# A change to a kernel

A Trainium2 kernel in raw Bass. Each change is traced through the code before it is run; then its result is given, and at the end why.

## The inputs

From the reference program:

~~~python
kernel_name = 'mk_seq_preln_d2_jaxref_r4_0e266a'
~~~

The reference program's inputs, by name, type and shape:

~~~text
L0_attn_x: float32 [1, 4096, 256]
L0_attn_Wk: float32 [64, 256]
L0_attn_Wv: float32 [64, 256]
L0_attn_Wq: float32 [64, 256]
L0_attn_fast_alpha: float32 []
L0_attn_slow_alpha: float32 []
L0_attn_nm_w1: float32 [128, 64]
L0_attn_nm_b1: float32 [128]
L0_attn_nm_w2: float32 [64, 128]
L0_attn_nm_b2: float32 [64]
L0_attn_ir_w1: float32 [64, 256]
L0_attn_ir_b1: float32 [64]
L0_attn_ir_w2: float32 [1, 64]
L0_attn_ir_b2: float32 [1]
L0_attn_pw: float32 [3, 256]
L0_attn_Wo: float32 [256, 64]
L0_attn_norm_w: float32 [64]
L0_ffn_w_router: float32 [256, 8]
L0_ffn_w1: float32 [8, 256, 1024]
L0_ffn_b1: float32 [8, 1024]
L0_ffn_w2: float32 [8, 1024, 256]
L0_ffn_b2: float32 [8, 256]
L1_attn_time_decay: float32 [256]
L1_attn_time_first: float32 [256]
L1_attn_W_tm: float32 [256, 768]
L1_attn_g1: float32 [256]
L1_attn_b1: float32 [256]
L1_attn_tmk: float32 [1, 1, 256]
L1_attn_tmv: float32 [1, 1, 256]
L1_attn_tmr: float32 [1, 1, 256]
L1_attn_W_cm: float32 [256, 1024]
L1_attn_W_cp: float32 [1024, 256]
L1_attn_g2: float32 [256]
L1_attn_b2: float32 [256]
L1_attn_cmk: float32 [1, 1, 256]
L1_attn_cmr: float32 [1, 1, 256]
L1_ffn_w1_w: float32 [1024, 256]
L1_ffn_w1_s: float32 [1024]
L1_ffn_w2_w: float32 [1024, 256]
L1_ffn_w2_s: float32 [1024]
L1_ffn_h1_w: float32 [1024, 1024]
L1_ffn_h1_s: float32 [1024]
L1_ffn_h2_w: float32 [1024, 1024]
L1_ffn_h2_s: float32 [1024]
L1_ffn_w3_w: float32 [256, 1024]
L1_ffn_w3_s: float32 [256]
~~~

## The kernel

This version passes the check below. Parts that the changes do not touch are left out, as marked.

~~~python
import math
import concourse.bass as bass
from concourse import mybir
from contextlib import ExitStack
S, D, DS, HID, NE = 4096, 256, 64, 1024, 8
CH = 128
NC = S // CH
KT = D // 128
BT = 512
NB = S // BT
CPB = BT // CH
PJ = 3 * DS + 3
LOGIT = 0.8472978603872034
SQUARES = 5
LEVELS = SQUARES + 3
# ... lines 16 to 51 left out
def build(nc, A):
# ... lines 53 to 56 left out
    with ctx:
# ... lines 58 to 147 left out
        X = st2f[:, 1024:2048].rearrange("p (a b c d n) -> p a b c d n", a=2, b=2, c=2, d=2)
# ... lines 149 to 181 left out
        B = [bank(f"bank{i}") for i in range(8)]
# ... lines 183 to 200 left out
        ap_ps, ap_rdy = sem1("LX_in_psum"), sem1("X_ready")
# ... lines 202 to 354 left out
        def _(dve):
# ... lines 356 to 420 left out
            def key_sums(b):
                dve.wait_ge(kq2_rdy, b + 1)
                V.tensor_reduce(small[:, RK, blk(b)], big[:, 0:CPB, :], AX.X, ALU.add)
                V.tensor_reduce(small[:, RQ, blk(b)], big[:, CPB:2 * CPB, :], AX.X, ALU.add).then_inc(kq2_out, 1)
                dve.wait_ge(pj_out, 2 * b + 2)
                go(V.tensor_tensor(big[:, 2 * CPB:3 * CPB, :], PR[:, blk(b), pj(0)], PR[:, blk(b), pj(2 * DS)], ALU.mult))
                go(V.tensor_reduce(small[:, QKD, blk(b)], big[:, 2 * CPB:3 * CPB, :], AX.X, ALU.add))
# ... lines 428 to 432 left out
                dve.wait_ge(us_out, cs.stop // CPB)
                V.tensor_tensor(small[:, RKU, cs], small[:, RK, cs], small[:, US, cs], ALU.mult)
                V.tensor_scalar(small[:, UB, cs], small[:, US, cs], beta[:, 1:2], None, ALU.mult).then_inc(nk_rdy, 1)
            def share_differences():
                go(V.tensor_tensor(small[:, T2, :], PR[:, :, PJ - 3], PR[:, :, PJ - 2], ALU.max))
                go(V.tensor_tensor(small[:, T2, :], small[:, T2, :], PR[:, :, PJ - 1], ALU.max))
                for n in range(3):
                    last = V.tensor_tensor(small[:, P0 + n, :], PR[:, :, PJ - 3 + n], small[:, T2, :], ALU.subtract)
                last.then_inc(sq_rdy, 1)
            def token_weights():
                key_norms(slice(EARLY, NC), 6)
                dve.wait_ge(sq_done, 7)
                go(V.tensor_tensor(small[:, T2, :], small[:, P0, :], small[:, P1, :], ALU.add))
                go(V.tensor_tensor(small[:, T2, :], small[:, T2, :], small[:, P2, :], ALU.add))
                go(V.reciprocal(small[:, T3, :], small[:, T2, :]))
                for n in range(3):
                    last = V.tensor_tensor(small[:, P0 + n, :], small[:, P0 + n, :], small[:, T3, :], ALU.mult)
                go(last)
                go(V.tensor_tensor(small[:, QKD, :], small[:, QKD, :], small[:, RK, :], ALU.mult))
                go(V.tensor_tensor(small[:, QKD, :], small[:, QKD, :], small[:, RQ, :], ALU.mult))
                for m in range(2):
                    V.tensor_scalar(small[:, T0 + 2 * m, :], small[:, P0 + m, :], scal[:, m:m + 1], None, ALU.mult)
                    last = V.tensor_tensor(small[:, T1 + 2 * m, :], small[:, P0 + m, :], small[:, QKD, :], ALU.mult)
                go(last)
            for i in range(NB):
                if i == 0:
                    deviations(groups[2], 3)
                if i == 2:
                    deviations(groups[3], 4)
                if i + 2 < NB:
                    z_rows(i + 2)
                if i == NB - 2:
                    key_norms(slice(0, EARLY), 5)
                if i >= 1:
                    neuron_rows(i - 1)
                projected(i, 0)
                if i >= 1:
                    importance(i - 1)
                projected(i, 1)
                if i == 0:
                    dve.wait_ge(ld_v, 16)
                    go(V.tensor_scalar(woN[:, :], woT, normw, None, ALU.mult))
                    V.memset(GR[:, :, :, :], 0.0)
                    V.memset(nsT[DS:2 * DS, :, :], 0.0)
                    go(V.memset(state[:, :, :], 0.0))
                if i < 2:
                    for b in (4 + 2 * i, 5 + 2 * i):
                        ln_stats(blk(b))
                if i == 1:
                    variances_of(groups[3])
                if 1 <= i < NB - 1:
                    key_sums(i - 1)
                if i == EARLY // CPB:
                    dve.sem_inc(sq_rdy, 1)
            dve.sem_inc(f_rdy, 1)
            dve.sem_inc(pp_rdy, 1)
            for h in range(2):
                for m in range(2):
                    go(V.tensor_copy(twin[half[h], m, :], ident[half[h], half[h]]))
            def masks(t, p, j, bk=4):
                c = t * 2 + j
                dve.wait_ge(g_ps, c + 1)
                gram = B[bk][:, 0:256].rearrange("p (m o n) -> p m o n", m=2, o=1)
                for h in range(2):
                    V.tensor_tensor(pair(p, j, 0)[half[h]], gram[half[h], :, :, half[h]].broadcast_to([DS, 2, 2, DS]),
                                    maskL[half[h], :, :, half[h]], ALU.mult)
                V.tensor_tensor(corner(p, j)[half[1]], gram[half[1], :, 0, half[0]], maskL[half[1], :, 0, half[0]], ALU.mult)
                qk = B[bk][:, 256:384].rearrange("p (o n) -> p o n", o=1)
                V.tensor_tensor(QM[:, p, j, :, :], qk.broadcast_to([128, 2, 128]), maskQ[:, :, :],
                                ALU.mult).then_inc(l_rdy, 1)
            def apply(t, p, n):
                for j in range(2):
                    inv = inverse(p, j)
                    x_ = X[:, p, j, :, :, :].rearrange("p a m d -> p (a m d)")
                    if n == 0:
                        dve.wait_ge(l_rdy, t * 2 + (j + 1))
                        V.tensor_tensor(inv, twin, pair(p, j, 0)[:, :, 1, :], ALU.subtract).then_inc(ap_rdy, 1)
                        continue
                    dve.wait_ge(ap_ps, t * (2 * (LEVELS - 1)) + (2 * (n - 1) + j + 1))
                    if n <= SQUARES:
# ... lines 513 to 519 stand in the diff
                c = t * 2 + j
                dve.wait_ge(w_ps, c + 1)
                V.tensor_tensor(Wb[:, j, :].rearrange("p (m n) -> p m n", m=2), X[:, p, j, 0, :, :],
                                B[6][:, 256:384].rearrange("p (m n) -> p m n", m=2), ALU.subtract).then_inc(w_rdy, 1)
            def next_state(t, j):
                c = t * 2 + j
                dve.wait_ge(pp_ps, c + 1)
                for m in range(2):
                    last = V.scalar_tensor_tensor(state[half[m], m, :], state[half[m], m, :], alC[half[m], m:m + 1],
                                                  B[6][half[m], 384 + m * DS:384 + (m + 1) * DS], ALU.mult, ALU.add)
                last.then_inc(f_rdy, 1)
            def partial_outputs(t, j):
                c = t * 2 + j
                k_, v_ = PR[:, c, pj(0)], PR[:, c, pj(DS)]
                by = lambda s_: small[:, s_, c:c + 1]
                from_fast, from_slow = B[6][:, 0:DS], B[6][:, DS:2 * DS]
                V.tensor_scalar(k_, from_fast, by(T0), None, ALU.mult).then_inc(po_st, 1)
                V.scalar_tensor_tensor(v_, from_fast, -0.5, v_, ALU.mult, ALU.add).then_inc(po_st, 1)
                dve.wait_ge(po_st, c * 5 + 1)
                V.scalar_tensor_tensor(k_, from_slow, by(T2), k_, ALU.mult, ALU.add).then_inc(po_st, 1)
                dve.wait_ge(po_st, c * 5 + 2)
                V.scalar_tensor_tensor(v_, from_slow, -0.5, v_, ALU.mult, ALU.add).then_inc(pp_rdy, 1)
            def rest_of_outputs(t, j):
                c = t * 2 + j
                k_ = PR[:, c, pj(0)]
                by = lambda s_: small[:, s_, c:c + 1]
                dve.wait_ge(po_st, c * 5 + 3)
                V.scalar_tensor_tensor(k_, Wb[:, j, 0:DS], by(T1), k_, ALU.mult, ALU.add).then_inc(po_st, 1)
                dve.wait_ge(po_st, c * 5 + 4)
                V.scalar_tensor_tensor(k_, Wb[:, j, DS:2 * DS], by(T3), k_, ALU.mult, ALU.add).then_inc(po_st, 1)
                dve.wait_ge(f_rdy, c + 2)
            def new_state(t, j):
                next_state(t, j)
                partial_outputs(t, j)
                rest_of_outputs(t, j)
            def fold_words(t, j):
                c = t * 2 + j
                dve.wait_ge(ck_ld[j], t * 16 + 16)
                dve.wait_ge(ck_st, c + 2)
                V.tensor_tensor(lowb[:, :], lowb[:, :], ckb[:, j, :], ALU.bitwise_or).then_inc(ck_st, 1)
            def neuron_gates(b):
                dve.wait_ge(vq_rdy, b + 1)
                go(V.tensor_reduce(small[:, UN, blk(b)], vsq, AX.X, ALU.add))
                V.tensor_scalar(small[:, NG_, blk(b)], small[:, UN, blk(b)], 1.0 / (1.0 + 1e-6), LOGIT, ALU.mult,
                                ALU.is_gt).then_inc(ng_rdy, 1)
            def neuron_steps(b):
                dve.wait_ge(gc_rdy, b + 1)
                go(V.scalar_tensor_tensor(bN, B[bank_of(b, "gate")][0:DS, :], 0.1, NU[:, b * BT:(b + 1) * BT], ALU.mult, ALU.mult))
            def neurons(b):
                q = b % 2
                first = 0.0 if b == 0 else nsT[0:DS, 1 - q, BT - 1:BT]
                V.tensor_tensor_scan(nsT[0:DS, q, :], aN, bN, first, ALU.mult, ALU.add).then_inc(ns_rdy, 1)
                dve.wait_ge(ns_rdy, b + 1)
            def outputs(b):
                dve.wait_ge(po_st, 5 * CPB * (b + 1))
                dve.wait_ge(nst_ps, b + 1)
                if b >= 1:
                    dve.wait_ge(ot_ps, b)
                for j in range(CPB):
                    c = b * CPB + j
                    last = V.scalar_tensor_tensor(ot[:, j, :], B[bank_of(b, "back")][:, j * CH:j * CH + DS], small[:, P2, c:c + 1],
                                                  PR[:, c, pj(0)], ALU.mult, ALU.add)
                last.then_inc(o_rdy, 1)
            def mean_squares(b):
                dve.wait_ge(os_rdy, b + 1)
                go(V.tensor_reduce(small[:, RO, blk(b)], ts, AX.X, ALU.add))
                V.tensor_scalar(small[:, RO, blk(b)], small[:, RO, blk(b)], 1.0 / DS, 1e-6, ALU.mult,
                                ALU.add).then_inc(ro_rdy, 1)
            def out_scale(b):
                dve.wait_ge(ro_d, b + 1)
                go(V.reciprocal(small[:, RO, blk(b)], small[:, RO, blk(b)]))
            def residual(b, h):
                dve.wait_ge(wo_ps, 2 * b + h + 1)
                for n in range(2):
                    c = b * CPB + 2 * n + h
                    last = V.scalar_tensor_tensor(x_tok[:, c, :], B[bank_of(b, "out")[h]][:, n * D:(n + 1) * D],
                                                  small[:, RO, c:c + 1], x_tok[:, c, :], ALU.mult, ALU.add)
                last.then_inc(x1_rdy, 1)
            def stats(b):
                dve.wait_ge(x1_rdy, 2 * b + 2)
# ... lines 600 to 618 left out
            def choose(b, n):
                src, m_ = ((LG[:, blk(b), :], M1), (lg2[:, :, :], M2))[n]
                which = (Z1[:, blk(b), WHO], small[:, UN, blk(b)])[n]
                go(V.tensor_reduce(small[:, m_, blk(b)], src, AX.X, ALU.max))
                if n == 1:
                    V.tensor_tensor(ge[:, GS], small[:, M2, blk(b)], small[:, M1, blk(b)], ALU.subtract).then_inc(ge_rdy, 1)
                go(V.tensor_tensor(pick[:, :, :], src, bc(small[:, m_, blk(b)]), ALU.is_equal))
                go(V.scalar_tensor_tensor(pick[:, :, :], pick[:, :, :], -64.0, iota8[:, :, :], ALU.mult, ALU.add))
                go(V.tensor_reduce(which, pick[:, :, :], AX.X, ALU.min))
                go(V.tensor_tensor(OH[:, blk(b), n, :], pick[:, :, :], bc(which), ALU.is_equal))
                if n == 0:
                    V.tensor_tensor(three(ge[:, GA]), src, bc(small[:, M1, blk(b)]), ALU.subtract)
                    go(V.scalar_tensor_tensor(lg2[:, :, :], OH[:, blk(b), 0, :], -3e38, LG[:, blk(b), :], ALU.mult, ALU.add))
                else:
                    go(V.tensor_tensor(mask[:, :, :], OH[:, blk(b), 0, :], OH[:, blk(b), 1, :], ALU.add))
                    for c in range(CPB - 1):
                        go(V.tensor_tensor(seen[:, b % 2, c + 1, :], seen[:, b % 2, c, :], mask[:, c, :], ALU.add))
                    V.tensor_tensor(seen[:, (b + 1) % 2, 0, :], seen[:, b % 2, CPB - 1, :], mask[:, CPB - 1, :],
                                    ALU.add).then_inc(rk_rdy, 1)
                    dve.wait_ge(rk_rdy, b + 1)
            GA, GS, GD, GF = slice(0, CPB * NE), *(slice(CPB * (NE + n), CPB * (NE + n + 1)) for n in range(3))
            def gates(b):
                dve.wait_ge(ge_d, b + 1)
                go(V.tensor_reduce(ge[:, GD], three(ge[:, GA]), AX.X, ALU.add))
                go(V.reciprocal(ge[:, GF], ge[:, GD]))
                go(V.tensor_tensor(Z1[:, blk(b), GL], ge[:, GF], ge[:, GS], ALU.mult))
                go(V.tensor_tensor(Z1[:, blk(b), DG], ge[:, GF], Z1[:, blk(b), GL], ALU.subtract))
            def take_ranks(b):
                dve.wait_ge(rk_ps, b + 1)
                rank = B[bank_of(b, "ranks")][:, 64:64 + CPB * NE].rearrange("p (c o e) -> p c o e", o=1, e=NE).broadcast_to([128, CPB, 2, NE])
                V.tensor_tensor(rkoh[:, :, :, :], OH[:, blk(b), :, :], rank, ALU.mult).then_inc(rk_tk, 1)
            def places(b):
                dve.wait_ge(rk_tk, b + 1)
                go(V.tensor_reduce(SF[:, blk(b), :], rkoh[:, :, :, :], AX.X, ALU.add))
                V.tensor_copy(slotz[:, blk(b), :], SF[:, blk(b), :]).then_inc(sl_rdy, 1)
            def at(u, parity, lag, stage, *args):
                b = block_of(u, parity, lag)
                if b is not None:
                    stage(b, *args)
            def turn(u):
                t, p, deltas, head, tail = u, u % 2, u < TURNS, u + 1 < TURNS, 1 <= u <= TURNS
                if deltas:
                    apply(t, p, 0)
                    fold_words(t, 0)
                at(u, 0, 6, take_logits)
                at(u, 0, 6, choose, 0)
                at(u, 1, 7, gates)
                at(u, 1, 7, take_ranks)
                if u == 0:
                    key_sums(LAST - 1)
                    neuron_rows(LAST)
                if deltas:
                    apply(t, p, 1)
                if u == 0:
                    importance(LAST)
                    key_sums(LAST)
                    dve.sem_inc(sq_rdy, 1)
                if tail:
                    rows_w(t - 1, 1 - p, 0)
                at(u, 0, 4, out_scale)
                at(u, 0, 6, choose, 1)
                at(u, 1, 3, neuron_steps)
                at(u, 1, 5, norm)
                if deltas:
                    apply(t, p, 2)
                if u == 0:
                    share_differences()
                if tail:
                    next_state(t - 1, 0)
                    partial_outputs(t - 1, 0)
                if deltas:
                    apply(t, p, 3)
                if head:
                    masks(t + 1, 1 - p, 0)
                if tail:
                    rest_of_outputs(t - 1, 0)
                at(u, 0, 4, residual, 0)
                at(u, 1, 3, neurons)
                at(u, 1, 7, places)
                if deltas:
                    apply(t, p, 4)
                if tail:
                    rows_w(t - 1, 1 - p, 1)
                at(u, 0, 4, residual, 1)
                at(u, 1, 3, outputs)
                if deltas:
# ... lines 705 to 712 stand in the diff
                if head:
                    masks(t + 1, 1 - p, 1)
                if u == 0:
                    token_weights()
# ... lines 717 to 723 stand in the diff
                    fold_words(t, 1)
                at(u, 0, 2, neuron_gates)
                at(u, 0, 4, stats)
                at(u, 0, 4, variances)
                at(u, 1, 3, mean_squares)
            go(V.tensor_scalar(seen[:, 0, 0, :], iota8[:, 0, :], float(S // 128), None, ALU.mult))
            for j in range(2):
                masks(0, 0, j, first_bank[j])
            for u in range(TURNS):
                turn(u)
            t, b5, b6, b7 = TURNS - 1, LAST - 2, LAST - 1, LAST
            take_logits(b5)
            choose(b5, 0)
            rows_w(t, t % 2, 0)
            out_scale(b6)
            new_state(t, 0)
            rows_w(t, t % 2, 1)
            choose(b5, 1)
            new_state(t, 1)
            neuron_gates(b7)
            residual(b6, 0)
            residual(b6, 1)
            neuron_steps(b7)
            neurons(b7)
            stats(b6)
            outputs(b7)
            take_ranks(b5)
            variances(b6)
            mean_squares(b7)
            norm(b6)
            gates(b5)
            places(b5)
            out_scale(b7)
            residual(b7, 0)
            residual(b7, 1)
            stats(b7)
            variances(b7)
            norm(b7)
            take_logits(b6)
            choose(b6, 0)
            choose(b6, 1)
            gates(b6)
            take_ranks(b6)
            places(b6)
            take_logits(b7)
            choose(b7, 0)
            choose(b7, 1)
            gates(b7)
            take_ranks(b7)
            places(b7)
            dve.wait_ge(rk_ps, NB + 1)
            go(V.scalar_tensor_tensor(cnt8[:, 0, :], iota8[:, 0, :], -float(S), B[7][:, 0:NE], ALU.mult, ALU.add))
            wide = cnt8[:, 0, :].rearrange("p (e o) -> p e o", o=1).broadcast_to([128, NE, S // TT])
            go(V.tensor_tensor(over[:, :, :], wide,
                               thr[:, :].rearrange("p (o t) -> p o t", o=1).broadcast_to([128, NE, S // TT]), ALU.is_gt))
            go(V.tensor_reduce(cnt8[:, 3, :], over[:, :, :], AX.X, ALU.add))
            go(V.tensor_scalar(cnt8[:, 3, :], cnt8[:, 3, :], float(MIN_TILES), None, ALU.max))
            go(V.tensor_tensor_scan(cnt8[:, 2, :], one_m[:, 0:NE], cnt8[:, 3, :], 0.0, ALU.mult, ALU.add))
            V.memset(tiles0[:, 0:1], 0)
            V.tensor_copy(own0[:, :], cnt8[0:1, 3, :])
            V.tensor_copy(tiles0[0:1, 1:NE + 1], cnt8[0:1, 2, :])
        @block.scalar
        def _(act):
            A_ = nc.scalar
            act.dma_start(scal[:, :], A["scalars"].rearrange("(o n) -> o n", o=1).broadcast_to([128, 3])).then_inc(ld_s, 16)
            act.dma_start(wvi[:, :, :], A["wvi"].rearrange("p (k n) -> p k n", k=KT)).then_inc(ld_w, 16)
            act.dma_start(sw[:, :], A["small_weights"]).then_inc(ld_v, 16)
            act.dma_start(wcat[:, :, :], A["wcat"].rearrange("p (k n) -> p k n", k=KT)).then_inc(ld_c, 16)
            def roots(n, cs):
                act.wait_ge(sq_rdy, n)
                A_.activation(small[:, T0, cs], small[:, T0, cs], ACT.Sqrt).then_inc(sq_done, 1)
            def key_roots(n, cs):
                act.wait_ge(sq_rdy, n)
                A_.activation(small[:, RK, cs], small[:, RK, cs], ACT.Sqrt)
                A_.activation(small[:, RQ, cs], small[:, RQ, cs], ACT.Sqrt).then_inc(sq_done, 1)
            def z_columns(b):
                act.wait_ge(zp_ps, b + 1)
                for k in range(KT):
                    last = A_.activation(zT[:, b % 2, k, :], B[k][:, :], ACT.Copy)
                last.then_inc(zT_rdy, 1)
            def v_columns(b):
                act.wait_ge(vi_ps, b + 1)
                A_.activation(vgT[0:DS, :], B[2][0:DS, :], ACT.Copy).then_inc(vT_rdy, 1)
            def importance_hidden(b):
                act.wait_ge(pj_ps, 2 * b + 1)
                A_.activation(vgT[DS:2 * DS, :], B[2][DS:2 * DS, :], ACT.Gelu, bias=b_ir1[DS:2 * DS, :]).then_inc(gT_rdy, 1)
            def neuron_hidden(b):
                act.wait_ge(hd_ps, b + 1)
                A_.activation(hT[:, :], B[6][:, :], ACT.Gelu, bias=b_nm1[:, :]).then_inc(hd_rdy, 1)
            def blk(b):
                return slice(b * CPB, (b + 1) * CPB)
            def key_squares(b):
                act.wait_ge(pj_out, 2 * b + 2)
                if b >= 1:
                    act.wait_ge(kq2_out, b)
                A_.activation(big[:, 0:CPB, :], PR[:, blk(b), pj(0)], ACT.Square)
                A_.activation(big[:, CPB:2 * CPB, :], PR[:, blk(b), pj(2 * DS)], ACT.Square).then_inc(kq2_rdy, 1)
            def prepare(t, p, j):
                c = t * 2 + j
                if t >= 2:
                    act.wait_ge(kqt_ps, c - 3)
                    act.wait_ge(x_rdy, c - 3)
                act.wait_ge(nk_rdy, 1 if c < EARLY else 2)
                by = lambda s_: small[:, s_, c:c + 1]
                A_.activation(KQ[:, p, j, 0, :], PR[:, c, pj(0)], ACT.Copy, scale=by(RK))
                A_.activation(KQ[:, p, j, 2:4, :], PR[:, c, pj(2 * DS)].rearrange("p (o d) -> p o d", o=1).broadcast_to([128, 2, DS]),
                              ACT.Copy, scale=by(RQ))
                A_.activation(KQ[:, p, j, 1, :], PR[:, c, pj(0)], ACT.Copy, scale=by(RKU)).then_inc(kq_rdy, 1)
            def right_side(t, p, j):
                c = t * 2 + j
                if t >= 2:
                    act.wait_ge(pp_ps, c - 3)
                act.wait_ge(kq_rdy, c + 1)
                for m in range(2):
                    A_.activation(KR[:, p, j, m, :], KQ[:, p, j, m, :], ACT.Copy, scale=rev[:, m:m + 1])
                    A_.activation(X[:, p, j, 1, m, :], KQ[:, p, j, m, :], ACT.Copy, scale=blam[:, m:m + 1])
                A_.activation(X[:, p, j, 0, 0, :], PR[:, c, pj(DS)], ACT.Copy, scale=beta[:, 0:1])
                A_.activation(X[:, p, j, 0, 1, :], PR[:, c, pj(DS)], ACT.Copy, scale=small[:, UB, c:c + 1]).then_inc(x_rdy, 1)
            def transposed(t, p, j, bk=4):
                c = t * 2 + j
                act.wait_ge(kqt_ps, c + 1)
                if t >= 2:
                    act.wait_ge(lq_rdy, c - 3)
                kqt = B[bk][:, 0:384].rearrange("p (a n) -> p a n", a=3)
                A_.activation(KQT[:, p, j, 0:3:2, :], kqt[:, 0:3:2, :], ACT.Copy)
                A_.activation(GR[half[0], j, 0:3:2, :], kqt[half[0], 0:3:2, :], ACT.Copy)
                A_.activation(GR[half[1], j, 1, :], kqt[half[1], 0, :], ACT.Copy).then_inc(kqt_rdy, 1)
            def square(t, p, n):
                for j in range(2):
                    act.wait_ge(sq_ps, t * (2 * SQUARES + 2) + (2 * n + j + 1))
                    if n == 1:
                        act.wait_ge(ap_rdy, t * (2 * LEVELS) + (j + 1))
                    src = B[j][:, 0:256].rearrange("p (m f n) -> p m f n", m=2, f=2)
                    to = pair(p, j, (n + 1) % 2)
                    if n < SQUARES - 1:
                        A_.activation(to, src, ACT.Copy).then_inc(sq_cp, 1)
                    else:
                        A_.activation(to[:, :, 0, :], src[:, :, 0, :], ACT.Copy).then_inc(sq_cp, 1)
            def corner_products(t, p):
                for j in range(2):
# ... lines 864 to 869 stand in the diff
                              ACT.Copy).then_inc(yt_rdy, 1)
            def v_squares(b):
                act.wait_ge(pp_rdy, b * CPB + (CPB + 1))
                A_.activation(vsq, PR[:, blk(b), pj(DS)], ACT.Square).then_inc(vq_rdy, 1)
            def decays(b):
                act.wait_ge(gc_ps, b + 1)
                if b >= 1:
                    act.wait_ge(ns_rdy, b)
                A_.activation(aN, B[bank_of(b, "gate")][0:DS, :], ACT.Copy, bias=1.0, scale=-0.1).then_inc(gc_rdy, 1)
            def o_squares(b):
                act.wait_ge(o_rdy, b + 1)
                A_.activation(ts, ot, ACT.Square).then_inc(os_rdy, 1)
            def out_root(b):
                act.wait_ge(ro_rdy, b + 1)
                A_.activation(small[:, RO, blk(b)], small[:, RO, blk(b)], ACT.Sqrt).then_inc(ro_d, 1)
            def out_columns(b):
                act.wait_ge(ot_ps, b + 1)
                if b >= 1:
                    act.wait_ge(wo_ps, 2 * b)
                A_.activation(oT2, B[bank_of(b, "o")][:, 0:256].rearrange("p (q n) -> p q n", q=2), ACT.Copy).then_inc(oT_rdy, 1)
            def gate_exponentials(b):
                act.wait_ge(ge_rdy, b + 1)
                n = CPB * (NE + 1)
                A_.activation(ge[:, 0:n], ge[:, 0:n], ACT.Exp).then_inc(ge_d, 1)
            def norm_root(b):
                act.wait_ge(ve_rdy, b + 1)
                A_.activation(small[:, VE, blk(b)], small[:, VE, blk(b)], ACT.Sqrt).then_inc(ve_d, 1)
            def rows(b, h):
                act.wait_ge(nm_rdy, b + 1)
                for c in range(b * CPB + 2 * h, b * CPB + 2 * h + 2):
                    last = A_.activation(Z1[:, c, 0:D], x_tok[:, c, :], ACT.Identity, bias=small[:, NM, c:c + 1],
                                         scale=small[:, RST1, c:c + 1])
                last.then_inc(z1_rdy, 1)
            def columns(b, k):
                act.wait_ge(z1_ps, 2 * b + k + 1)
                if b >= 1 and k == 0:
                    act.wait_ge(lg_ps, b)
                A_.activation(zT[:, 0, k, :], B[bank_of(b, "z")[k]][:, :], ACT.Copy).then_inc(z1T_rdy, 1)
            def at(u, parity, lag, stage, *args):
                b = block_of(u, parity, lag)
                if b is not None:
                    stage(b, *args)
            def turn(u):
                t, p, deltas, head, tail = u, u % 2, u < TURNS, u + 1 < TURNS, 1 <= u <= TURNS
                if deltas:
                    square(t, p, 0)
                if u == 0:
                    key_squares(LAST - 1)
                if tail:
                    yt(t - 1)
                at(u, 0, 4, out_root)
                at(u, 1, 5, norm_root)
                if deltas:
                    square(t, p, 1)
                if u == 0:
                    key_squares(LAST)
                if head:
                    transposed(t + 1, 1 - p, 0)
                at(u, 1, 3, decays)
                at(u, 0, 4, out_columns)
                if deltas:
                    square(t, p, 2)
                    right_side(t, p, 0)
                at(u, 1, 5, rows, 0)
                if u == 0:
                    key_roots(6, slice(EARLY, NC))
                if deltas:
                    square(t, p, 3)
                    right_side(t, p, 1)
                at(u, 1, 5, rows, 1)
                at(u, 0, 6, gate_exponentials)
                if u == 0:
                    act.wait_ge(sq_rdy, 7)
                    A_.activation(small[:, P0:P0 + 3, :], small[:, P0:P0 + 3, :], ACT.Exp).then_inc(sq_done, 1)
                if deltas:
                    square(t, p, 4)
                if head:
                    transposed(t + 1, 1 - p, 1)
                at(u, 1, 5, columns, 0)
                if t + 2 < TURNS:
# ... lines 950 to 1010 left out
        def _(pe):
# ... lines 1012 to 1084 left out
            def level(t, p, n):
                for j in range(2):
# ... lines 1087 to 1090 left out
                    elif n == LEVELS - 1:
# ... lines 1092 to 1102 left out
                    if n == 0:
                        continue
                    pe.wait_ge(ap_rdy, t * (2 * LEVELS) + (2 * (n - 1) + j + 1))
# ... lines 1106 to 1109 left out
                    elif n < LEVELS - 1:
# ... lines 1111 to 1115 left out
                        for m in range(2):
                            for h in half:
                                last = T.matmul(out[h, :, m, :], inv[h, m, :], X[h, p, j, :, m, :], start=True, stop=True)
                    else:
                        for m in range(2):
                            last = T.matmul(out[half[1], :, m, :], corner_inverse(p, j)[half[0], m, :], X[half[0], p, j, :, m, :],
                                            start=True, stop=True)
                    last.then_inc(ap_ps, 1)
            def y_transposes(t, p):
                pe.wait_ge(ap_rdy, (t + 1) * (2 * LEVELS))
                pe.wait_ge(pp_rdy, t * 2 + 1)
                for j in range(2):
                    last = T.transpose(B[6][:, j * 128:(j + 1) * 128], X[:, p, j, 1, :, :].rearrange("p m d -> p (m d)"), I_)
# ... lines 1129 to 1206 left out
            def turn(u):
                t, p, deltas, head, tail = u, u % 2, u < TURNS, u + 1 < TURNS, 1 <= u <= TURNS
                for n in range(LEVELS):
# ... lines 1210 to 2278 left out
        def _(dve):
# ... lines 2280 to 2358 left out
            go(V.tensor_reduce(flw[:, 0:1], lowb[:, :], AX.X, ALU.max))
            go(V.tensor_copy(flg[:, 0:1], flw[:, 0:1]))
            dve.wait_ge(lows_rdy, 2 * NB)
            go(V.tensor_reduce(flg[:, 1:2], lows[:, :, 0], AX.X, ALU.add))
# ... lines 2363 to 2551 left out
        class Layer:
            def __init__(self, n, into, spare):
# ... lines 2554 to 2560 left out
                X = 4 * (n % 2)
                self.X, self.Y = X, 4 - X
# ... lines 2563 to 2647 left out
        def _(dve):
# ... lines 2649 to 2692 left out
            def sums(lay, what, m):
                step = (1, 3, 4, 5, 6)[what]
                bank = B[(lay.X if step % 2 == 0 else lay.Y) + m][:, :]
# ... lines 2696 to 2797 left out
        def _(act):
# ... lines 2799 to 2842 left out
            def first_copy(lay, m):
# ... lines 2844 to 2846 left out
                A_.activation(U2[:, m, :], B[lay.X + m][:, :], ACT.Copy).then_inc(p1_rdy, 1)
            def gelu(lay, what, m):
# ... lines 2849 to 2851 left out
                if what == G_11:
                    act.wait_ge(prod, read(lay.use + 2) - 3 + m)
                    act.wait_ge(t_rdy, summed_tokens(lay.n, T_1, 1))
                    src = B[lay.X + m][:, :]
# ... lines 2856 to 2935 left out
        def _(pe):
# ... lines 2937 to 2945 left out
            def blocks(exact):
# ... lines 2947 to 2962 left out
                def hidden(lay):
# ... lines 2964 to 2995 left out
                    for step in range(7):
# ... lines 2997 to 3003 left out
                        for m in range(4):
                            free(step, m)
                            bank = B[(lay.X if step % 2 == 0 else lay.Y) + m][:, :]
# ... lines 3007 to 3098 left out
~~~

## The check

Each version is built for the chip and then run in the instruction-level simulator with its race detector on. The run must end, and the outputs must be finite and agree with the reference within bounds. A version can fail by a data race, a semaphore race, a deadlock, NaN or inf, wrong values, a read of memory that it has not written, or a refusal by the build. The simulator fills memory that was never written with NaN and refuses most reads of bytes that still belong to an earlier tile.

## Change 1, to the kernel above

~~~diff
--- before.py
+++ after.py
@@ -513,7 +513,7 @@
                         V.tensor_tensor(inv, inv, B[2 + j][:, 0:128].rearrange("p (m n) -> p m n", m=2),
                                         ALU.add).then_inc(ap_rdy, 1)
                     elif n < LEVELS - 1:
-                        V.tensor_copy(x_, B[2 + j][:, 0:256]).then_inc(ap_rdy, 1)
+                        continue
                     else:
                         V.tensor_tensor(x_[half[1]], x_[half[1]], B[2 + j][half[1], 0:256], ALU.subtract).then_inc(ap_rdy, 1)
             def rows_w(t, p, j):
@@ -705,8 +705,8 @@
                     apply(t, p, 5)
                 if tail:
                     next_state(t - 1, 1)
+                    partial_outputs(t - 1, 1)
                     if not head:
-                        partial_outputs(t - 1, 1)
                         rest_of_outputs(t - 1, 1)
                 if deltas:
                     apply(t, p, 6)
@@ -717,7 +717,6 @@
                 if deltas:
                     apply(t, p, 7)
                 if tail and head:
-                    partial_outputs(t - 1, 1)
                     rest_of_outputs(t - 1, 1)
                 if deltas:
                     dve.wait_ge(ap_rdy, (t + 1) * (2 * LEVELS))
@@ -864,6 +863,9 @@
                     act.wait_ge(sq_ps, t * (2 * SQUARES + 2) + (2 * SQUARES + j + 1))
                     A_.activation(corner_inverse(p, j)[half[0]], B[j][half[0], 0:128].rearrange("p (m n) -> p m n", m=2),
                                   ACT.Copy).then_inc(sq_cp, 1)
+                    act.wait_ge(ap_ps, t * (2 * (LEVELS - 1)) + (2 * (LEVELS - 3) + j + 1))
+                    A_.activation(X[:, p, j, :, :, :].rearrange("p a m d -> p (a m d)"), B[2 + j][:, 0:256],
+                                  ACT.Copy).then_inc(ap_rdy, 1)
             def yt(t):
                 act.wait_ge(yt_ps, t + 1)
                 A_.activation(YT[:, :, :], B[6][:, 0:256].rearrange("p (j n) -> p j n", j=2),
~~~

### Trace

1. The diff, hunk by hunk.
 - DVE `apply`: at n = 6 the copy of `B[2 + j][:, 0:256]` into X and its `ap_rdy` increment give way to `continue`. The `ap_ps` wait stays.
 - DVE `turn`: `partial_outputs(t - 1, 1)` now runs right after `next_state(t - 1, 1)` whether or not `head` holds. The later call is dropped. It touches `B[6]`, PR, `po_st`, `pp_rdy`.
 - ACT `corner_products`: for each j, a wait on `ap_ps`, an activation Copy from `B[2 + j]` to X, and an `ap_rdy` increment.

2. Counts. LEVELS = 8, SQUARES = 5. `ap_ps` rises 14 per t, since PE skips n = 0. The old wait at n = 6 was `t*14 + 2*5 + j+1`. The new ACT wait has `2 * (LEVELS - 3)` = 10, so it is 11 and 12 at t = 0, the same values. `ap_rdy` per t was 16, all from DVE. It is now 14 from DVE (n = 0..5 and 7) and 2 from ACT, again 16. At t = 0 `wait_ge(ap_rdy, (t + 1) * (2 * LEVELS))` wants 16, at t = 7 it wants 128. Totals agree.

3. Legality of the new copy. ScalarE may read PSUM and write SBUF. Source is 256 columns, half a bank when fp32. The destination is `X[:, p, j, :, :, :]` flattened, a*m*d = 256, the same view as `x_`. The write to X follows PE's level 6 reads of X[j] through `ap_ps` 11 or 12, and the bank is written before that count. Both are sound.

4. Moved `partial_outputs`. Do the `po_st` counts keep their meaning? For a chunk c it adds three, with waits `c*5+1` and `c*5+2`. `rest_of_outputs` waits `c*5+3`, `c*5+4` and adds two. Only apply(6), or apply(6) and apply(7), now stands between them, and neither touches `po_st`. At u = 1, c = 1: starts at 5, waits 6, 7, 8, 9, ends 10. At the last tail turn inside the loop the order is likewise partial then rest. `next_state` already waited `pp_ps` >= c+1. The inputs `small[T0]` and `small[T2]` come from `token_weights` at u = 0. The move only advances `pp_rdy`; nothing printed is harmed.

5. The two writers of `ap_rdy`. Which increments can meet each PE wait `t*16 + 2*(n-1) + j+1`? Up to level 5, waits up to 10 are fed by DVE alone, if ACT has not begun. Level 6, j = 0 waits 11 (DVE n = 5, j = 0). Its matmuls raise `ap_ps` to 11, and ACT's j = 0 copy needs exactly that. ACT could then bring `ap_rdy` to 12 before DVE's n = 5, j = 1 does. Whether it can depends on where PE issues the corner product that ACT awaits with `sq_ps` 11. Lines 1087 to 1090, 1092 to 1102 and 1111 to 1115 are left out, so this place remains open.

6. Level 7, at t = 0. PE j = 0 waits `ap_rdy` >= 13: twelve from DVE plus ACT's j = 0. It multiplies and raises `ap_ps` to 13. DVE apply(7), j = 0, waits `ap_ps` >= 13, subtracts on `x_[half[1]]`, and increments `ap_rdy`. PE j = 1 waits `ap_rdy` >= 14, which should mean that X[j = 1] has been copied. Two increments can supply it: ACT's j = 1 copy, and DVE's subtraction for j = 0 (13 + 1 = 14).

7. Is ACT's j = 1 copy ordered before that DVE increment? DVE's chain is PE level 7 j = 0, then `ap_ps` 13. PE's chain contains ACT's j = 0 increment only. ACT's j = 1 iteration comes after it: wait `sq_ps` 12, corner copy with `sq_cp`, wait `ap_ps` 12, X copy, `ap_rdy`. An unseen PE wait on `sq_cp` 12 would cover the corner copy, which precedes the X copy, not the X copy itself. DVE's `wait_ge(ap_ps, ...)` at n = 6 proves that PE wrote the bank, not that ACT has copied it. No printed line orders the two. The old code had both on DVE, with n = 6, j = 1 queued before n = 7, j = 0; that order left with the move.

8. Repetition. At t = 1 the wait is 30, with DVE 14+13 and ACT 2+1 making 30 too, and the same holds at the last t. If the wrong increment wins, PE reads X[half[0]] for j = 1 before the copy lands, a data race behind the semaphore race. No deadlock follows, because ACT's waits depend on PE work issued earlier or on corner products issued as before.

9. Weighing. Totals, operand legality and the moved outputs hold. The fault is `ap_rdy` fed by two unordered engines: the PE wait for 14 at level 7 can be met by either. The ambiguous wait precedes the unordered read of X, so the forecast is a semaphore race, ahead of a data race or wrong values.

Verdict before the run: it fails with a semaphore race (chance of passing: 7 in 100).

### Result

The version failed with a semaphore race.

~~~text
SemaphoreRace: Activation (I-3176) increments semaphore 137:X_ready from 12 to 13 and is not ordered after PE (I-4895)'s wait for it >= 12, which can be met by DVE (I-929) (incremented it to 12) and also by this update: on hardware the wait may pass after either.
~~~

## Trying a fix

The wait for 12 is PE's at t = 0, level 6, j = 1 (2 * 5 + 2), meant for DVE's `apply` n = 5, j = 1, the increment to 12. The Activation increment from 12 to 13 is the j = 0 X copy added to `corner_products`, which waits only for `sq_ps` 11 and `ap_ps` 11, both ordered before neither that wait nor DVE's twelfth increment. The added `.then_inc(ap_rdy, 1)` is the fault. Step 5 left this case open; steps 6 to 8 give its sibling at 14, which needs the same cure. ACT's copy needs its own semaphore, awaited by PE per j at level 7. DVE must supply the two missing `ap_rdy` counts, after `ap_ps` 12 has proved PE past its wait, so that every other threshold keeps its value.

~~~diff
--- before.py
+++ after.py
@@ -200,4 +200,5 @@
         sq_ps, sq_cp = sem1("square_in_psum"), sem1("square_taken")
         ap_ps, ap_rdy = sem1("LX_in_psum"), sem1("X_ready")
+        xcopy_rdy = sem1("X_copied_by_act")
         yt_ps, yt_rdy = sem1("YT_in_psum"), sem1("YT_ready")
         w_ps, w_rdy, f_rdy, pp_ps, pp_rdy = (sem1("Yf_in_psum"), sem1("w_ready"), sem1("state_ready"), sem1("pred_in_psum"), sem1("pred_taken"))
@@ -514,5 +515,7 @@
                                         ALU.add).then_inc(ap_rdy, 1)
                     elif n < LEVELS - 1:
-                        continue
+                        if j == 1:
+                            dve.sem_inc(ap_rdy, 1)
+                            dve.sem_inc(ap_rdy, 1)
                     else:
                         V.tensor_tensor(x_[half[1]], x_[half[1]], B[2 + j][half[1], 0:256], ALU.subtract).then_inc(ap_rdy, 1)
@@ -866,5 +869,5 @@
                     act.wait_ge(ap_ps, t * (2 * (LEVELS - 1)) + (2 * (LEVELS - 3) + j + 1))
                     A_.activation(X[:, p, j, :, :, :].rearrange("p a m d -> p (a m d)"), B[2 + j][:, 0:256],
-                                  ACT.Copy).then_inc(ap_rdy, 1)
+                                  ACT.Copy).then_inc(xcopy_rdy, 1)
             def yt(t):
                 act.wait_ge(yt_ps, t + 1)
@@ -1106,4 +1109,6 @@
                         continue
                     pe.wait_ge(ap_rdy, t * (2 * LEVELS) + (2 * (n - 1) + j + 1))
+                    if n == LEVELS - 1:
+                        pe.wait_ge(xcopy_rdy, 2 * t + j + 1)
                     if n <= SQUARES:
                         for m in range(2):
~~~

Each semaphore now has one writing engine: `ap_rdy` still gains 16 per t, all from DVE, and `xcopy_rdy` gains two from ACT. PE cannot start level 7 on X[j], or overwrite its bank, before ACT's copy for that j. Risks are one more semaphore, a hidden PE order that makes ACT's new `ap_ps` wait close a cycle, and a fault of the moved `partial_outputs` that the first race hid. They weigh less than the closed ordering. Chance of passing: 77 in 100.

The patched version passed the check.

The run confirms that the patched version passes; it was not run on a chip. The patch cures the wait for 12 and, with `xcopy_rdy`, the wait for 14, though no run tested that hunk alone. ACT keeps the copy, at the price of a semaphore, a PE wait and two DVE increments. "ordered before neither" is false: they are ordered after neither. "every other threshold" is a guess for left-out lines.

## Why change 1 failed

An increment that a wait for at least a count did not count is safe when it is ordered after the wait, or after the increments that the wait counted; the message reports one ordered after neither. Before the change DVE's queue gave that order, which the Trainium skill's page "PSUM — Partial Sum Buffer" calls strict FIFO.

A chip could be harmed: the count does not say who raised it, so PE could read `inv` for j = 1 before the addition lands.

The trace in hindsight. Step 5 reached the reported place, wait 12 with ACT ahead of DVE's n = 5, j = 1, but left it open on left-out PE lines; the message settles that nothing there orders the pair. Steps 6, 7 and 9 settled on another wait, "the PE wait for 14 at level 7". By the printed lines that is a second fault of the same kind, not run alone; the patched version lacks it, since there only DVE raises `ap_rdy` and PE awaits ACT's copy on `xcopy_rdy`.

Step 6 is false in "twelve from DVE plus ACT's j = 0": once 12 is met by 11 + 1, level 6, j = 1 can raise `ap_ps` to 12, and then 11 from DVE plus 2 from ACT can make 13. Step 9's "The fault is" the wait for 14 misses the earlier one at 12.

The moved `partial_outputs`, cleared in step 4, stays in the patched version. Step 4 is false in "Only apply(6), or apply(6) and apply(7), now stands between them": with `head`, `masks(t + 1, 1 - p, 1)` stands there too, and without `head` nothing does. `masks` does not touch `po_st`, so the counts in that step still hold.

To carry over. When one of several increments of a counting semaphore moves to another engine, test every wait from the first value the new incrementer can supply, and ask whether it can stand in for the old engine's still pending increment. Equal totals do not answer that.
